# A change to a kernel

A Trainium2 kernel in raw Bass. Each change is traced through the code before it is run; then its result is given, and at the end why.

## The inputs

From the reference program:

~~~python
kernel_name = 'mk_prb_d1_jaxref_r4_4b138d'
~~~

The reference program's inputs, by name, type and shape:

~~~text
L0_attn_x: float32 [2, 4096, 512]
L0_attn_qk_w: float32 [512, 512]
L0_attn_vg_w: float32 [1024, 512]
L0_attn_o_w: float32 [512, 512]
L0_attn_a_w: float32 [16, 512]
L0_attn_b_w: float32 [16, 512]
L0_attn_b_bias: float32 [16]
L0_attn_beta_bias: float32 [16]
L0_attn_A_log: float32 [16]
L0_attn_dt_bias: float32 [16]
L0_attn_q_conv_w: float32 [256, 1, 4]
L0_attn_k_conv_w: float32 [256, 1, 4]
L0_attn_v_conv_w: float32 [512, 1, 4]
L0_ffn_gate_up_packed: int32 [2816, 64]
L0_ffn_gate_up_scales: float16 [4, 2816]
L0_ffn_down_packed: int32 [512, 176]
L0_ffn_down_scales: float16 [11, 512]
~~~

## The kernel

This version passes the check below. Parts that the changes do not touch are left out, as marked.

~~~python
from contextlib import ExitStack
import numpy as np
import concourse.bass as bass
from concourse import mybir
F32 = mybir.dt.float32
F16 = mybir.dt.float16
BF16 = mybir.dt.bfloat16
I32 = mybir.dt.int32
ALU = mybir.AluOpType
ACT = mybir.ActivationFunctionType
AX = mybir.AxisListType
P = 128
NB = 2
C = 512
KB = C // P
H, DK, DV = 16, 16, 32
# ... lines 17 to 22 stand in the diff
NQKV = 8
TAPS = 4
# ... lines 25 to 27 left out
class Counts:
    def __init__(self, nc, ctx, per, credit):
        self.nc, self.ctx, self.per, self.credit = nc, ctx, per, credit
        self.sems, self.now, self.looked_back = {}, {}, set()
        self.apart = (nc.sync, nc.gpsimd)
# ... lines 33 to 36 left out
    def totals(self):
        per = {}
        for (name, where, _), k in self.now.items():
            if where == "loop":
                per[name] = per.get(name, 0) + k
        return per, self.looked_back
class Pair:
    def __init__(self, cnt, base, off, where):
        self.cnt, self.base, self.off, self.where = cnt, base, off, where
# ... lines 46 to 52 left out
    def done(self, ins, name, n=1):
        ins.then_inc(self.cnt.sem(name), n)
        self.cnt.now[self.key(name)] = self.cnt.now.get(self.key(name), 0) + n
    def need(self, eng, name, k, back=0, apart=False):
        cnt = self.cnt
        if self.where == "prologue":
            eng.wait_ge(cnt.sem(name), k)
            return
        if back:
            cnt.looked_back.add(name)
        per = cnt.per.get(name, 1000)
        rest = (self.off - back) * per + k + (per if name in cnt.credit else 0)
        if cnt.per:
            assert k <= per and (rest >= 1 or isinstance(self.base, int)), (name, k, per, rest)
        if isinstance(self.base, int):
            eng.wait_ge(cnt.sem(name), max(self.base * per + rest, 1))
            return
        eng.wait_ge(cnt.sem(name), self.base * per + max(rest, 1))
        if apart or eng in cnt.apart:
            eng.sem_inc(cnt.sem("carrier"), 1)
    def own(self, eng, name, apart=False):
        self.need(eng, name, self.cnt.now[self.key(name)], apart=apart)
def build(nc, A, out, per, credit):
    NIT = A["x"].shape[1] // P
    scr_a = nc.dram_tensor("scr_a", (NB, NC, CH, H, CH), F32).ap()
    scr_t = nc.dram_tensor("scr_t", (NB, NC, H, CH, CH), F32).ap()
    with ExitStack() as ctx:
        cnt = Counts(nc, ctx, per, credit)
        def sb(name, shape, dt=F32):
            return ctx.enter_context(nc.sbuf_tensor(name, shape, dt))
        wqkv = sb("wqkv", [P, KB, NQKV * P])
# ... lines 84 to 86 left out
        wgu = sb("wgu", [P, KB, 2 * FI])
        wdn = sb("wdn", [P, FM, C])
        cw = sb("cw", [P, NQKV, TAPS])
        ident = sb("ident", [P, P])
        later = sb("later", [P, P])
        upto = sb("upto", [P, P])
# ... lines 93 to 99 stand in the diff
        bias = sb("bias", [P, 2, 2 * H])
        biasS = sb("biasS", [P, 2 * H])
        alog = sb("alog", [P, H])
        negA = sb("negA", [P, H])
        eps = sb("eps", [P, 4])
# ... lines 105 to 107 left out
        inner = sb("inner", [P, FM, NB * P])
        cin = inner[:, :, :].rearrange("p m t -> p (m t)")[:, 0:NQKV * NB * (P + TAPS - 1)].rearrange(
            "p (m b t) -> p m b t", m=NQKV, b=NB)
        halo = sb("halo", [P, NQKV, NB, TAPS - 1])
        qkv = sb("qkv", [P, NQKV, NB * P])
        R = sb("R", [P, NB, H, DV + DK])
        sq = sb("sq", [P, NB, C])
# ... lines 115 to 118 left out
        kt = sb("kt", [P, NB, H * DK])
        knq = sb("knq", [P, NHALF, 2, 2, P])
        kbT = sb("kbT", [P, NHALF, P])
        qtT = sb("qtT", [P, NB, NHALF, P])
# ... lines 123 to 136 stand in the diff
        zz = sb("zz", [P, NB, 2 * H])
        ee = sb("ee", [P, NB, 2 * H])
# ... lines 139 to 141 left out
        ex = sb("ex", [P, NB, 2 * H + NHALF * NC])
# ... lines 143 to 149 left out
        so = sb("so", [P, NB, H])
        ro = sb("ro", [P, NB, H])
        ys = sb("ys", [P, NB])
        yr = sb("yr", [P, NB])
        st = sb("st", [P, NB, 6])
# ... lines 155 to 166 stand in the diff
        for kb in range(KB):
            for q in range(4):
                dq.append((A["gup"][PW * kb:PW * (kb + 1), q * QC:(q + 1) * QC],
                           A["gus"][kb:kb + 1, q * QC:(q + 1) * QC], wgu[:, kb, q * QC:(q + 1) * QC], QC))
        for m in range(FM):
            dq.append((A["dnp"][PW * m:PW * (m + 1), :], A["dns"][m:m + 1, :], wdn[:, m, :], C))
        N_LOAD = 16
        block = ctx.enter_context(nc.Block())
        pro = Pair(cnt, 0, 0, "prologue")
        def run(eng, step):
            step(eng, None, Pair(cnt, 0, 0, "first"), True)
            with eng.Fori(0, NIT - 2) as it:
                t = Pair(cnt, it, 0, "loop")
                step(eng, t, t.next(), True)
            t = Pair(cnt, NIT - 2, 0, "peeled")
# ... lines 182 to 193 stand in the diff
                    n.done(eng.dma_start(xt[:, b, :], A["x"][b, bass.ds((n.number + 1) * P, P), :]), "xl", 16)
            if t:
# ... lines 196 to 201 left out
            n.need(eng, "outd", 16 * NB, back=1)
            for b in range(NB):
                n.done(eng.dma_start(obuf[:, b, :], A["x"][b, bass.ds(n.number * P, P), :]), "xr", 16)
            for b in range(NB):
# ... lines 206 to 208 left out
                for c in range(NC):
                    p0 = (b * NC + c) * H
                    n.done(eng.dma_start(la[p0:p0 + H, :, :], scr_a[b, c].rearrange("j h i -> h j i")), "Al", 16)
            n.need(eng, "T", 1)
# ... lines 213 to 223 stand in the diff
                             (upto[:, :], A["upto"]), (tri[:, :], A["tri"]),
                             (bdmask[:, :], A["bdmask"]), (inch[:, :], A["inch"]),
                             (par[:, :], A["par"]), (shift[:, :], A["shift"]),
                             (cw[:, :, :], A["cw"]),
                             (alog[:, :], A["alog"].broadcast_to([P, H])),
                             (bias[:, 0, :], A["bias1"].broadcast_to([P, 2 * H])),
                             (bias[:, 1, :], A["bias2"].broadcast_to([P, 2 * H])),
# ... lines 231 to 234 left out
                pro.done(eng.dma_start(dst, src), "c0", 16)
            for b in range(NB):
                pro.done(eng.dma_start(xt[:, b, :], A["x"][b, 0:P, :]), "pxl", 16)
            for i, (words, scales, _, w) in enumerate(dq):
                if i >= 2:
                    pro.need(eng, "dq", i - 1)
                for j in range(W):
                    pro.done(eng.dma_start(raw[i % 2][j:P:W, 0:w], words), f"dl{i % 2}", 16)
                pro.done(eng.dma_start(scl[i % 2][:, 0:w], scales.broadcast_to([P, w])), f"dl{i % 2}", 16)
            run(eng, sp_step)
        def pool_step(eng, t, n, more):
            if not n:
                return
            def masked_g(b):
                n.done(eng.tensor_tensor(gm[:, :, :], g[:, b, :].unsqueeze(2).broadcast_to([P, H, CH]),
                                         tri[:, :].unsqueeze(1).broadcast_to([P, H, CH]), ALU.mult), "gm")
            n.need(eng, "g", 1)
            n.need(eng, "S", NB * NC, back=1)
            masked_g(0)
            n.need(eng, "ow", NB, back=1)
            for b in range(NB):
                n.done(eng.tensor_copy(kqn[:, b, 0:H * DK].rearrange("p (h d) -> p h d", d=DK),
                                       g[:, b, :].unsqueeze(2).broadcast_to([P, H, DK])), "gx")
            n.need(eng, "L", 1)
# ... lines 259 to 265 stand in the diff
        @block.gpsimd
        def _(eng):
            for name in sorted(credit):
                eng.sem_inc(cnt.sem(name), per[name])
            pro.need(eng, "c0", 16 * N_LOAD)
            run(eng, pool_step)
        def rsqrt(eng, tile, out_, in_, bias_, name, scale=1.0):
            tile.done(eng.activation(out_, in_, ACT.Ln, bias=bias_, scale=scale), name)
            tile.own(eng, name)
            tile.done(eng.activation(out_, out_, ACT.Exp, scale=-0.5), name)
        def act_step(eng, t, n, more):
            def project(m):
                if not n:
                    return
                n.need(eng, "pj", m + 1)
                if m == 0:
                    n.need(eng, "yd", NB, back=1)
                n.done(eng.activation(cin[:, m, :, TAPS - 1:], PS[:, 4 + m % 2, 0:NB * P].rearrange(
                    "p (b t) -> p b t", b=NB), ACT.Copy), "pcp")
                n.own(eng, "pcp")
                if m == 0:
                    n.need(eng, "halo", 1)
                    n.need(eng, "vT", NB, back=1)
                n.done(eng.activation(qkv[:, m, :].rearrange("p (b t) -> p b t", b=NB), cin[:, m, :, 0:P],
                                      ACT.Copy, scale=cw[:, m, 0:1]), "tap0")
            def ffn(m):
                n.need(eng, "gu", m + 1)
                if m >= 2:
                    n.need(eng, "h", m - 1)
                else:
                    n.need(eng, "h", FM, back=1)
# ... lines 297 to 304 stand in the diff
                                          ACT.Copy), "Ycp")
                    t.done(eng.activation(u[b].rearrange("p (k h s) -> p k h s", k=2, h=HG), XW[:, :, :, 0:DV],
                                          ACT.Copy), "Xcp")
            if n:
                for b in range(NB):
                    n.need(eng, "xT", b + 1)
                    n.need(eng, "gu", FM, back=1)
                    n.done(eng.activation(xnT[:, :, b * P:(b + 1) * P],
                                          PS[:, 4 + b, :].rearrange("p (k t) -> p k t", k=KB), ACT.Copy), "xTcp")
            if t:
                for b in range(NB):
                    t.need(eng, "YT", b + 1)
                    t.need(eng, "ku", NB * NC, back=1)
                    t.done(eng.activation(YT[:, b, :, :].rearrange("p f t -> p (f t)"), PS[:, 6 + b, 0:NHALF * P],
                                          ACT.Copy), "YTcp")
            project(0)
            if n:
                n.need(eng, "zab", 1)
                n.done(eng.activation(ee[:, :, :], zz[:, :, :], ACT.Exp), "e1")
                n.own(eng, "e1")
                n.done(eng.activation(lnz[:, :, :], ee[:, :, 0:H], ACT.Ln, bias=1.0), "ln1")
# ... lines 326 to 342 stand in the diff
                return
            n.need(eng, "cum", NB)
            n.need(eng, "S", NB * NC, back=1)
            n.done(eng.activation(ex[:, :, :].rearrange("p b n -> p (b n)"), PS[:, 2, 0:NB * (2 * H + NHALF * NC)],
                                  ACT.Exp), "gexp")
# ... lines 348 to 354 stand in the diff
            n.need(eng, "go", 1)
            n.need(eng, "o2", NB, back=1)
# ... lines 357 to 359 left out
            n.need(eng, "cv", NQKV)
            n.done(eng.activation(qkv[:, 4:NQKV, :], qkv[:, 4:NQKV, :], ACT.Silu), "sil")
            for b in range(NB):
                n.need(eng, "qkT", b + 1)
                n.need(eng, "oT", b + 1, back=1)
# ... lines 365 to 377 stand in the diff
                    n.need(eng, "gram", b)
                else:
                    n.need(eng, "gram", NB, back=1)
                for e in range(2):
                    n.done(eng.activation(knq[:, :, e, :, :], PS[:, 6, :].rearrange("p (w f t) -> p f w t", w=2,
                                                                                    f=NHALF),
                                          ACT.Copy, scale=par[:, e:e + 1]), "kqcp")
                n.need(eng, "kbT", b + 1)
                n.done(eng.activation(kbT[:, :, :].rearrange("p f t -> p (f t)"), PS[:, 7, 0:NHALF * P], ACT.Copy),
                       "kbcp")
# ... lines 388 to 403 stand in the diff
                n.own(eng, "ysq")
                rsqrt(eng, n, yr[:, b:b + 1], ys[:, b:b + 1], eps[:, 2:3], "yr", scale=1.0 / C)
        @block.scalar
        def _(eng):
            pro.need(eng, "c0", 16 * N_LOAD)
            pro.done(eng.activation(negA[:, :], alog[:, :], ACT.Exp), "pA")
            pro.need(eng, "pmv", 1)
            rsqrt(eng, pro, rst[:, :], mv[:, :, 1], eps[:, 1:2], "prst")
            run(eng, act_step)
        def bc(ap, n):
            return ap.unsqueeze(len(ap.shape)).broadcast_to(list(ap.shape) + [n])
        def ln_stats(eng, tile, name):
            for b in range(NB):
                tile.done(eng.bn_stats(st[:, b, :], xt[:, b, :]), name + "st")
            tile.own(eng, name + "st", apart=True)
            for b in range(NB):
                tile.done(eng.bn_aggr(mv[:, b, :], st[:, b, :]), name if b == NB - 1 else name + "a")
        def ln_apply(eng, tile, name):
            for b in range(NB):
                tile.done(eng.tensor_scalar(xt[:, b, :], xt[:, b, :], mv[:, b, 0:1], rst[:, b:b + 1], ALU.subtract,
                                            ALU.mult), name)
        def dequantise(eng):
            for i, (_, _, dst, w) in enumerate(dq):
                pro.need(eng, f"dl{i % 2}", 16 * (W + 1) * (i // 2 + 1))
                def step(ins):
                    pro.done(ins, "dv")
                    pro.own(eng, "dv")
                nb, a, s, q = nib[:, 0:w], t_a[:, 0:w], t_s[:, 0:w], t_g[:, 0:w]
                step(eng.tensor_tensor(nb, raw[i % 2][:, 0:w], shift[:, 0:1].broadcast_to([P, w]),
                                       ALU.logical_shift_right))
                step(eng.tensor_scalar(nb, nb, 15, None, ALU.bitwise_and))
                step(eng.tensor_scalar(s, nb, 8.0, 8.0, ALU.is_ge, ALU.mult))
                step(eng.tensor_tensor(a, nb, s, ALU.subtract))
                step(eng.tensor_scalar(q, a, 4.0, 0.0, ALU.subtract, ALU.max))
                pro.done(eng.tensor_scalar(s, s, -0.125, 0.5, ALU.mult, ALU.add), "dv")
                step(eng.tensor_tensor(q, q, a, ALU.add))
                step(eng.tensor_scalar(a, a, 6.0, 0.0, ALU.subtract, ALU.max))
                step(eng.scalar_tensor_tensor(out=q, in0=a, scalar=2.0, in1=q, op0=ALU.mult, op1=ALU.add))
# ... lines 442 to 449 stand in the diff
                    return
                for k in range(1, TAPS):
                    for mm in (m, m + 1):
                        if k == 1:
                            n.need(eng, "tap0", mm + 1)
                        elif mm == m:
                            n.own(eng, "cva")
                        acc = qkv[:, mm, :].rearrange("p (b t) -> p b t", b=NB)
                        ins = eng.scalar_tensor_tensor(out=acc, in0=cin[:, mm, :, k:k + P], scalar=cw[:, mm, k:k + 1],
                                                       in1=acc, op0=ALU.mult, op1=ALU.add)
                        n.done(ins, "cv" if k == TAPS - 1 else "cva")
            def ffn(m):
                n.need(eng, "sg", m + 1)
                if m == 0:
                    n.own(eng, "halo2")
                n.done(eng.tensor_tensor(inner[:, m, :], sg[:, m % 2, :], PS[:, 4 + m % 2, NB * P:2 * NB * P],
# ... lines 466 to 485 stand in the diff
            if n:
                n.need(eng, "yd", NB, back=1)
                n.done(eng.tensor_copy(cin[:, :, :, 0:TAPS - 1], halo[:, :, :, :]), "halo")
                n.need(eng, "ab", 1)
                n.done(eng.tensor_tensor(z[:, :, :], PS[:, 6, 0:NB * 2 * H].rearrange("p (b n) -> p b n", b=NB),
                                         biasS[:, :].unsqueeze(1).broadcast_to([P, NB, 2 * H]), ALU.add), "z0")
                n.own(eng, "z0")
                n.done(eng.tensor_scalar(zz[:, :, :], z[:, :, :], -1.0, None, ALU.mult), "za")
                n.own(eng, "za")
# ... lines 495 to 498 left out
            if n:
# ... lines 500 to 503 left out
                n.own(eng, "g0")
                n.done(eng.tensor_tensor(g[:, :, :], g[:, :, :], negA[:, :].unsqueeze(1).broadcast_to([P, NB, H]),
                                         ALU.mult), "g0")
                n.own(eng, "b0")
                n.done(eng.reciprocal(bet[:, :, :], bet[:, :, :]), "b0")
                n.own(eng, "g0")
                n.done(eng.tensor_scalar(g[:, :, :], g[:, :, :], G_FLOOR, None, ALU.max), "g")
                n.own(eng, "b0")
                n.done(eng.tensor_scalar(bet[:, :, :], bet[:, :, :], 2.0, None, ALU.mult), "b0")
            for c in range(1, NC):
# ... lines 514 to 519 left out
            if t:
                for b in range(NB):
                    t.need(eng, "sqo", b + 1)
                    t.done(eng.tensor_reduce(so[:, b, :], sq[:, b, :].rearrange("p (h v) -> p h v", v=DV), AX.X,
# ... lines 524 to 540 stand in the diff
                    t.done(eng.tensor_tensor(obuf[:, b, :], obuf[:, b, :], PS[:, b, :], ALU.add), "of")
            if not n:
                return
            for b in range(NB):
# ... lines 545 to 552 stand in the diff
            n.done(eng.tensor_copy(cn[:, :, H:], rr[:, :, H:]), "cf")
            n.done(eng.tensor_tensor(ckb[:, :, :], rr[:, :, H:], bet[:, :, :], ALU.mult), "cf")
            n.done(eng.tensor_tensor(ckg[:, :, :], rr[:, :, H:], ex[:, :, 0:H], ALU.mult), "cf")
            n.own(eng, "cf")
            n.done(eng.tensor_tensor(cqg[:, :, :], cn[:, :, 0:H], ex[:, :, 0:H], ALU.mult), "cf")
            n.done(eng.tensor_tensor(ckt[:, :, :], ckb[:, :, :], ex[:, :, H:2 * H], ALU.mult), "cf")
            n.own(eng, "cf")
            for b in range(NB):
# ... lines 561 to 567 stand in the diff
                put(kbq[:, b, 0:C // 2].rearrange("p (h d) -> p h d", d=DK), pq[:, H:, :], ckb[:, b, :])
# ... lines 569 to 575 stand in the diff
                n.need(eng, "kbT", b + 1)
                def heads(ap):
                    return ap.rearrange("p (f g e i) -> p g f (e i)", f=NHALF, g=4, e=2)
                Gq = PS[:, 0:4, 0:4 * CH].rearrange("p g (f n) -> p g f n", f=NHALF)
                Gk = PS[:, 0:4, 4 * CH:8 * CH].rearrange("p g (f n) -> p g f n", f=NHALF)
                Db = D[:, b, :, :].rearrange("p h i -> p (h i)")
# ... lines 582 to 589 stand in the diff
                w, r = j + 1, CH - 1 - j
                if j:
                    n.own(eng, "su")
                pr = lp[:, 0:r * w].rearrange("p (c i) -> p c i", c=w)
                n.done(eng.tensor_tensor(pr, la[:, j, j + 1:].unsqueeze(1).broadcast_to([P, w, r]),
                                         bc(lt[:, 0:w, j], r), ALU.mult), "su")
                n.own(eng, "su")
                tail = lt[:, 0:w, j + 1:]
                n.done(eng.tensor_tensor(tail, tail, pr, ALU.subtract), "T" if j == CH - 2 else "su")
                if j % 4 == 3 and nf < FM:
                    ffn(nf)
                    nf += 1
            while nf < FM:
                ffn(nf)
                nf += 1
            if more:
                n.need(eng, "xl", 16 * NB)
                ln_stats(eng, n, "mv")
# ... lines 608 to 615 stand in the diff
        def _(eng):
# ... lines 617 to 623 stand in the diff
            pro.own(eng, "pn")
            pro.done(eng.tensor_scalar(negm[:, :], tri[:, :], 1.0, 30000.0, ALU.subtract, ALU.mult), "pn")
            pro.need(eng, "pA", 1)
            pro.done(eng.tensor_scalar(negA[:, :], negA[:, :], -1.0, None, ALU.mult), "pn")
            pro.need(eng, "pxl", 16 * NB)
            ln_stats(eng, pro, "pmv")
# ... lines 630 to 635 stand in the diff
                    return
                if m < 2:
                    n.need(eng, "xTcp", NB)
                else:
                    n.need(eng, "pcp", m - 1)
                for kb in range(KB):
                    ins = eng.matmul(PS[:, 4 + m % 2, 0:NB * P], wqkv[:, kb, m * P:(m + 1) * P], xnT[:, kb, :],
                                     start=(kb == 0), stop=(kb == KB - 1))
                n.done(ins, "pj")
            def ffn(m):
                if m < 2:
                    n.need(eng, "pcp", NQKV)
                else:
                    n.need(eng, "h", m - 1)
                if n.where == "first" and m == 0:
                    pro.need(eng, "dq", 4 * KB)
                for w in range(2):
                    for kb in range(KB):
                        ins = eng.matmul(PS[:, 4 + m % 2, w * NB * P:(w + 1) * NB * P],
                                         wgu[:, kb, w * FI + m * P:w * FI + (m + 1) * P], xnT[:, kb, :],
# ... lines 656 to 670 stand in the diff
                    if n.where == "first":
                        pro.need(eng, "pxn", b + 1)
                    else:
                        n.need(eng, "xn", b + 1, back=1)
# ... lines 675 to 678 left out
            if t:
                for b in range(NB):
                    t.need(eng, "Ycp", b + 1)
                    for f in range(NHALF):
                        ins = eng.transpose(PS[:, 6 + b, f * P:(f + 1) * P], Y[:, b, f * P:(f + 1) * P], ident[:, :])
                    t.done(ins, "YT")
            if n:
                n.need(eng, "xTcp", NB)
                if t:
                    t.need(eng, "YTcp", 1)
# ... lines 689 to 693 left out
            project(0)
            for c in range(NC):
                s = slice(c * CH, (c + 1) * CH)
# ... lines 697 to 744 stand in the diff
                        ins = eng.matmul(PS[:, b, :], oT[b][:, kb, :], wo[:, kb, :], start=(kb == 0),
                                         stop=(kb == KB - 1))
# ... lines 747 to 749 left out
            def log_decay(b):
                n.need(eng, "z0", 1)
# ... lines 752 to 754 left out
                n.done(eng.matmul(PS[:, 6 + b, :], identb[:, :], negm[:, :].unsqueeze(1).broadcast_to([P, H, CH]),
# ... lines 756 to 765 left out
            for b in range(NB):
                o = b * (2 * H + NHALF * NC)
                eng.matmul(PS[:, 2, o:o + H], upto[:, :], g[:, b, :], start=True, stop=True)
                eng.matmul(PS[:, 2, o + H:o + 2 * H], later[:, :], g[:, b, :], start=True, stop=True)
                for f in range(NHALF):
                    o2 = o + 2 * H + f * NC
                    ins = eng.matmul(PS[:, 2, o2:o2 + NC], kqn[:, b, f * P:(f + 1) * P], inch[:, :], start=True,
# ... lines 773 to 776 left out
            for b in range(NB):
                n.need(eng, "sil", 1)
                n.need(eng, "D", b + 1)
# ... lines 780 to 782 left out
            for b in range(NB):
                n.need(eng, "sil", 2)
                n.need(eng, "of", b + 1, back=1)
# ... lines 786 to 793 stand in the diff
                    n.need(eng, "kqcp", 2 * b)
                    n.need(eng, "kbcp", 2 * b)
                for m in range(4):
                    ins = eng.transpose(PS[:, 6, m * P:(m + 1) * P], kqn[:, b, m * P:(m + 1) * P], ident[:, :])
                n.done(ins, "kqT")
# ... lines 799 to 805 stand in the diff
                    n.need(eng, "vcp", NB, apart=True)
                    n.need(eng, "gs", NB, apart=True)
                else:
                    n.need(eng, "AP", b, apart=True)
                for f in range(NHALF):
                    for c in range(NC):
                        s = slice(c * CH, (c + 1) * CH)
                        for e in range(2):
                            for q in range(4):
                                r = slice(q * 32, (q + 1) * 32)
                                o = PS[s, q, 0:8 * CH].rearrange("p (w n i) -> p w n i", w=2, i=CH)[:, :, 2 * f + e, :]
# ... lines 817 to 829 stand in the diff
        @block.tensor
        def _(eng):
            pro.need(eng, "c0", 16 * N_LOAD)
            pro.need(eng, "pz", 6)
            pro.need(eng, "pn", 4)
            run(eng, pe_step)
    return cnt.totals()
def _constants():
    t = np.arange(P)
    same = (t[:, None] // CH) == (t[None, :] // CH)
    f = np.float32
    hd = t // DK
    return {
        "ident": np.eye(P, dtype=f),
# ... lines 844 to 850 stand in the diff
    }
def _layout(inp):
    a = {k: np.asarray(v) for k, v in inp.items()}
    x = a["L0_attn_x"]
    cwt = np.concatenate([a["L0_attn_q_conv_w"], a["L0_attn_k_conv_w"], a["L0_attn_v_conv_w"]])[:, 0, :]
    vg = a["L0_attn_vg_w"]
    z = np.zeros(H, np.float32)
    return {
        "x": x,
        "wqkv": np.concatenate([a["L0_attn_qk_w"], vg[:C]]).T,
        "wg": vg[C:].T,
        "wab": np.concatenate([a["L0_attn_a_w"], a["L0_attn_b_w"]]).T,
        "wo": a["L0_attn_o_w"].T,
        "cw": cwt.reshape(NQKV, P, TAPS).transpose(1, 0, 2),
        "alog": a["L0_attn_A_log"][None, :],
        "bias1": np.concatenate([a["L0_attn_dt_bias"], a["L0_attn_b_bias"]])[None, :],
        "bias2": np.concatenate([z, a["L0_attn_beta_bias"]])[None, :],
# ... lines 868 to 872 left out
def _program(nc, arrays, per, credit=()):
# ... lines 874 to 882 left out
    per, credit = _program(bacc.Bacc("TRN2", target_bir_lowering=False, num_devices=1), arrays, {})
# ... lines 884 to 887 left out
~~~

## The check

Each version is built for the chip and then run in the instruction-level simulator with its race detector on. The run must end, and the outputs must be finite and agree with the reference within bounds. A version can fail by a data race, a semaphore race, a deadlock, NaN or inf, wrong values, a read of memory that it has not written, or a refusal by the build. The simulator fills memory that was never written with NaN and refuses most reads of bytes that still belong to an earlier tile.

## Change 1, to the kernel above

~~~diff
--- before.py
+++ after.py
@@ -17,6 +17,8 @@
 HG = 8
 NHALF = H // HG
 CH = 32
+NR = 4
+PV = 2 * DV
 NC = P // CH
 FI = 1408
 FM = FI // P
@@ -93,7 +95,7 @@
         tri = sb("tri", [P, CH])
         negm = sb("negm", [P, CH], BF16)
         identb = sb("identb", [P, P], BF16)
-        bdmask = sb("bdmask", [P, HG * DV])
+        bdmask = sb("bdmask", [P, PV])
         inch = sb("inch", [P, NC])
         par = sb("par", [P, 2])
         shift = sb("shift", [P, 1], I32)
@@ -123,14 +125,15 @@
         work = sb("work", [P, C])
         gm = work[:, :].rearrange("p (h i) -> p h i", h=H)
         lp = work
-        tmp = work[:, :].rearrange("p (f n) -> p f n", f=NHALF)
+        tmp = work[:, 0:NHALF * PV].rearrange("p (f n) -> p f n", f=NHALF)
         D = sb("D", [P, NB, H, CH])
         la = sb("la", [P, CH, CH])
         lt = sb("lt", [P, CH, CH])
-        bd = sb("bd", [P, NB, H, P])
+        stage = sb("stage", [P, 5 * (FI // 2)])
+        tT = stage[:, 0:NB * H * CH].rearrange("p (b h i) -> p b h i", b=NB, h=H)
         Y = sb("Y", [P, NB, H * DK])
         YT = sb("YT", [P, NB, NHALF, P])
-        S = sb("S", [P, NB, NHALF, HG * DV])
+        S = sb("S", [P, NC, NB, NHALF, PV])
         gs = sb("gs", [P, NB, C])
         sg = sb("sg", [P, 2, NB * P])
         z = sb("z", [P, NB, 2 * H])
@@ -155,12 +158,16 @@
         mv = sb("mv", [P, NB, 2])
         rst = sb("rst", [P, NB])
         PS = ctx.enter_context(nc.psum_tensor("PS", [P, 8, 512], F32))
+        def paired(w, b):
+            o = (w * NB + b) * NHALF * PV
+            return PS[:, 0:NR, o:o + NHALF * PV].rearrange("p r (f n) -> p f r n", f=NHALF)
+        def by_pair(ap):
+            return ap.rearrange("p (f r n) -> p f r n", f=NHALF, r=NR)
         QC = FI // 2
-        bdf = bd[:, :, :, :].rearrange("p b h t -> p (b h t)")
-        raw = [bdf[:, i * QC:(i + 1) * QC].bitcast(I32) for i in range(2)]
-        nib = bdf[:, 2 * QC:3 * QC].bitcast(I32)
-        t_s = bdf[:, 3 * QC:4 * QC]
-        t_a = bdf[:, 4 * QC:5 * QC]
+        raw = [stage[:, i * QC:(i + 1) * QC].bitcast(I32) for i in range(2)]
+        nib = stage[:, 2 * QC:3 * QC].bitcast(I32)
+        t_s = stage[:, 3 * QC:4 * QC]
+        t_a = stage[:, 4 * QC:5 * QC]
         scl = [la[:, :, :].rearrange("p j i -> p (j i)").bitcast(F16)[:, i * QC:(i + 1) * QC] for i in range(2)]
         t_g = lt[:, :, :].rearrange("p j i -> p (j i)")[:, 0:QC]
         dq = []
@@ -182,12 +189,6 @@
             step(eng, t, t.next(), False)
             step(eng, Pair(cnt, NIT - 1, 0, "last"), None, False)
         def sp_step(eng, t, n, more):
-            if t:
-                for b in range(NB):
-                    t.need(eng, "X", b + 1)
-                    for c in range(NC):
-                        s = slice(c * CH, (c + 1) * CH)
-                        t.done(eng.dma_start(bd[s, b, :, s], D[s, b, :, :]), "Pbd", 16)
             if more:
                 n.need(eng, "xT", NB)
                 for b in range(NB):
@@ -213,11 +214,11 @@
             n.done(eng.dma_start(scr_t[:, :, :, :, :].rearrange("b c h j i -> (b c h) (j i)"),
                                  lt[:, :, :].rearrange("p j i -> p (j i)")), "Tw", 16)
             n.need(eng, "Tw", 16)
-            n.need(eng, "Pu", NB, back=1)
+            n.need(eng, "X", 1, back=1)
             for b in range(NB):
                 for c in range(NC):
                     s = slice(c * CH, (c + 1) * CH)
-                    n.done(eng.dma_start(bd[s, b, :, s], scr_t[b, c].rearrange("h j i -> j h i")), "Tbd", 16)
+                    n.done(eng.dma_start(tT[s, b, :, :], scr_t[b, c].rearrange("h j i -> j h i")), "Ttok", 16)
         @block.sync
         def _(eng):
             for dst, src in ((ident[:, :], A["ident"]), (later[:, :], A["later"]),
@@ -259,7 +260,7 @@
             masked_g(1)
             n.need(eng, "Tw", 16, back=1)
             if n.where == "first":
-                pro.need(eng, "bd0", 1)
+                pro.need(eng, "dq", len(dq))
             n.done(eng.memset(lt[:, :, :], 0.0), "lt0")
             n.own(eng, "lt0")
             n.done(eng.memset(lt[:, :, :].rearrange("p j i -> p (j i)")[:, 0:CH * CH:CH + 1], 1.0), "lt0")
@@ -297,8 +298,8 @@
                 n.done(eng.activation(sg[:, m % 2, :], PS[:, 4 + m % 2, 0:NB * P], ACT.Silu), "sg")
             if t:
                 t.need(eng, "Aw", 16 * NB)
-                for b in range(NB):
-                    t.need(eng, "X", b + 1)
+                t.need(eng, "X", 1)
+                for b in range(NB):
                     XW = PS[:, 2 * b:2 * b + 2, 0:HG * (DV + DK)].rearrange("p k (h s) -> p k h s", h=HG)
                     t.need(eng, "YT", b + 1, back=1)
                     t.done(eng.activation(Y[:, b, :].rearrange("p (k h s) -> p k h s", k=2, h=HG), XW[:, :, :, DV:],
@@ -326,17 +327,20 @@
             for m in range(1, 5):
                 project(m)
             if t:
-                for b in range(NB):
-                    t.need(eng, "Pu", b + 1)
-                    t.done(eng.activation(sq[:, b, :], PS[:, 2 + b, :], ACT.Square), "sqo")
+                t.need(eng, "Pu", 1)
+                for b in range(NB):
+                    t.done(eng.activation(by_pair(sq[:, b, :]), paired(1, b), ACT.Square), "sqo")
             project(5)
             if t:
-                for b in range(NB):
-                    t.need(eng, "so", b + 1)
-                    rsqrt(eng, t, ro[:, b, :], so[:, b, :], eps[:, 3:4], "ro", scale=1.0 / DV)
-            for b in range(NB):
-                project(6 + b)
-                if t:
+                t.need(eng, "so", NB)
+                rsqrt(eng, t, ro[:, :, :], so[:, :, :], eps[:, 3:4], "ro", scale=1.0 / DV)
+            for m in range(6, NQKV):
+                project(m)
+            if n:
+                ffn(0)
+                ffn(1)
+            if t:
+                for b in range(NB):
                     t.need(eng, "oT", b + 1)
                     t.done(eng.activation(oT[b].rearrange("p k t -> p (k t)"), PS[:, 6 + b, :], ACT.Copy), "oTcp")
             if not n:
@@ -348,7 +352,7 @@
             for b in range(NB):
                 n.need(eng, "L", b + 1)
                 if b == 0:
-                    n.need(eng, "Pbd", 16 * NB * NC, back=1)
+                    n.need(eng, "Pu", 1, back=1)
                 n.done(eng.activation(D[:, b, :, :].rearrange("p h i -> p (h i)"), PS[:, 6 + b, :], ACT.Exp), "D")
             n.need(eng, "cv", 4)
             n.done(eng.activation(qkv[:, 0:4, :], qkv[:, 0:4, :], ACT.Silu), "sil")
@@ -365,13 +369,12 @@
                 n.done(eng.activation(sq[:, b, :], PS[:, 6 + b, :], ACT.Square), "sq")
             for b in range(NB):
                 n.need(eng, "vT", b + 1)
-                n.need(eng, "X", b + 1, back=1)
+                n.need(eng, "X", 1, back=1)
                 n.done(eng.activation(R[:, b, :, 0:DV], PS[:, b, :].rearrange("p (h v) -> p h v", h=H), ACT.Copy),
                        "vcp")
             n.need(eng, "ss", NB)
             rsqrt(eng, n, rr[:, :, :], ss[:, :, :], eps[:, 0:1], "rk")
-            ffn(0)
-            ffn(1)
+            ffn(2)
             for b in range(NB):
                 n.need(eng, "kqT", b + 1)
                 if b:
@@ -388,16 +391,16 @@
                 n.need(eng, "ku", NB * NC, back=1)
                 n.done(eng.activation(qtT[:, b, :, :].rearrange("p f t -> p (f t)"), PS[:, 7, NHALF * P:2 * NHALF * P],
                                       ACT.Copy), "kbcp")
-                ffn(2 + b)
-            for m in range(4, FM):
+                ffn(3 + b)
+            for m in range(5, FM):
                 ffn(m)
             if more:
                 n.need(eng, "mv", 1)
                 rsqrt(eng, n, rst[:, :], mv[:, :, 1], eps[:, 1:2], "rst")
             n.need(eng, "gram", NB)
-            for b in range(NB):
-                n.need(eng, "yd", b + 1)
-                if b:
+            for i, b in enumerate((1, 0)):
+                n.need(eng, "yd", i + 1)
+                if i:
                     n.own(eng, "ysq")
                 n.done(eng.activation(knq[:, :, :, :, :].rearrange("p f e w t -> p (f e w t)")[:, 0:C],
                                       PS[:, 4 + b, :], ACT.Square, accum_out=ys[:, b:b + 1]), "ysq")
@@ -442,8 +445,6 @@
                 step(eng.tensor_tensor(q, q, s, ALU.mult))
                 pro.done(eng.tensor_tensor(dst, q, scl[i % 2][:, 0:w], ALU.mult), "dq")
                 pro.own(eng, "dq")
-            pro.done(eng.memset(bdf[:, :], 0.0), "bd0")
-            pro.own(eng, "bd0")
         def dve_step(eng, t, n, more):
             def conv(m):
                 if not n:
@@ -466,20 +467,23 @@
                                          ALU.mult), "h")
             def u_rows(c):
                 s = slice(c * CH, (c + 1) * CH)
-                for b in range(NB):
-                    t.need(eng, "YS", NB * c + b + 1)
-                    t.need(eng, "Xcp", b + 1)
-                    t.done(eng.tensor_tensor(u[b][s, :], u[b][s, :], PS[s, b, :], ALU.subtract), "u")
+                t.need(eng, "YS", c + 1)
+                t.need(eng, "Xcp", NB)
+                for b in range(NB):
+                    ub = by_pair(u[b][s, :])
+                    t.done(eng.tensor_tensor(ub, ub, paired(0, b)[s], ALU.subtract), "u")
             def state(c):
                 for b in range(NB):
                     t.need(eng, "ku", NB * c + b + 1)
-                    t.done(eng.tensor_tensor(tmp[:, :, :], PS[:, b, :].rearrange("p (f n) -> p f n", f=NHALF),
-                                             bdmask[:, :].unsqueeze(1).broadcast_to([P, NHALF, HG * DV]), ALU.mult),
+                    t.done(eng.tensor_tensor(tmp[:, :, :], PS[:, 6 + b, 0:NHALF * PV].rearrange("p (f n) -> p f n",
+                                                                                              f=NHALF),
+                                             bdmask[:, :].unsqueeze(1).broadcast_to([P, NHALF, PV]), ALU.mult),
                            "tm")
                     t.own(eng, "tm")
                     for f in range(NHALF):
                         k = 2 * H + f * NC + c
-                        ins = eng.scalar_tensor_tensor(out=S[:, b, f, :], in0=S[:, b, f, :], scalar=ex[:, b, k:k + 1],
+                        ins = eng.scalar_tensor_tensor(out=S[:, (c + 1) % NC, b, f, :], in0=S[:, c, b, f, :],
+                                                       scalar=ex[:, b, k:k + 1],
                                                        in1=tmp[:, f, :], op0=ALU.mult, op1=ALU.add)
                         t.done(ins, "S" if f == NHALF - 1 else "S0")
                     t.own(eng, "S")
@@ -524,17 +528,25 @@
                                              ALU.add), "so")
             conv(4)
             if t:
-                for b in range(NB):
-                    t.need(eng, "ro", 2 * (b + 1))
-                    oh = sq[:, b, :].rearrange("p (h v) -> p h v", v=DV)
-                    t.done(eng.tensor_tensor(oh, PS[:, 2 + b, :].rearrange("p (h v) -> p h v", v=DV),
-                                             bc(ro[:, b, :], DV), ALU.mult), "o1")
+                t.need(eng, "ro", 2)
+                for b in range(NB):
+                    for f in range(NHALF):
+                        hs = slice(f * HG, (f + 1) * HG)
+                        oh = sq[:, b, hs.start * DV:hs.stop * DV].rearrange("p (r e v) -> p r e v", r=NR, e=2)
+                        rb = bc(ro[:, b, hs].rearrange("p (r e) -> p r e", e=2), DV)
+                        ins = eng.tensor_tensor(oh, PS[:, 0:NR, (NB + b) * NHALF * PV + f * PV:][:, :, 0:PV].rearrange(
+                            "p r (e v) -> p r e v", e=2), rb, ALU.mult)
+                        t.done(ins, "o1" if f == NHALF - 1 else "o1a")
                     t.own(eng, "o1")
                     t.need(eng, "gs", NB)
                     t.done(eng.tensor_tensor(sq[:, b, :], sq[:, b, :], gs[:, b, :], ALU.mult), "o2")
             conv(6)
+            if n and n.where == "first":
+                dequantise(eng)
             if n:
                 n.done(eng.tensor_copy(halo[:, :, :, :], cin[:, :, :, P:]), "halo2")
+                ffn(0)
+                ffn(1)
             if t:
                 for b in range(NB):
                     t.need(eng, "ow", b + 1)
@@ -545,8 +557,6 @@
                 n.need(eng, "sq", b + 1)
                 n.done(eng.tensor_reduce(ss[:, b, :], sq[:, b, :].rearrange("p (h d) -> p h d", d=DK), AX.X,
                                          ALU.add), "ss")
-            if n.where == "first":
-                dequantise(eng)
             n.need(eng, "rk", 2)
             n.need(eng, "gexp", 1)
             n.done(eng.tensor_scalar(cn[:, :, 0:H], rr[:, :, 0:H], float(DK) ** -0.5, None, ALU.mult), "cf")
@@ -561,7 +571,7 @@
                 pq = PS[:, 6 + b, :].rearrange("p (h d) -> p h d", d=DK)
                 if b == 0:
                     n.need(eng, "Aw", 16 * NB, back=1)
-                    n.need(eng, "Pu", NB, back=1)
+                    n.need(eng, "Pu", 1, back=1)
                 def put(dst, src, coef, name="pr"):
                     n.done(eng.tensor_tensor(dst, src, bc(coef, DK), ALU.mult), name)
                 put(kqn[:, b, :].rearrange("p (h d) -> p h d", d=DK), pq, cn[:, b, :])
@@ -569,7 +579,7 @@
                 put(kbq[:, b, C // 2:].rearrange("p (h d) -> p h d", d=DK), pq[:, 0:H, :], cqg[:, b, :])
                 put(kt[:, b, :].rearrange("p (h d) -> p h d", d=DK), pq[:, H:, :], ckt[:, b, :])
                 put(R[:, b, :, DV:], pq[:, H:, :], ckg[:, b, :], "prod")
-                ffn(b)
+            ffn(2)
             for b in range(NB):
                 n.need(eng, "gram", b + 1)
                 n.need(eng, "D", b + 1)
@@ -582,8 +592,10 @@
                 n.done(eng.tensor_tensor(heads(kbq[:, b, :]), Gk, heads(Db), ALU.mult), "A")
                 n.own(eng, "A")
                 n.done(eng.tensor_tensor(heads(Db), Gq, heads(Db), ALU.mult), "AP")
-                ffn(2 + b)
-            nf = 4
+                ffn(3 + b)
+            ffn(5)
+            ffn(6)
+            nf = 7
             n.need(eng, "lt0", 2)
             n.need(eng, "Al", 16 * NB * NC)
             for j in range(CH - 1):
@@ -608,8 +620,8 @@
                 n.need(eng, "rst", 2)
                 ln_apply(eng, n, "xn")
             n.need(eng, "xr", 16 * NB)
-            for b in range(NB):
-                n.need(eng, "yr", 2 * (b + 1))
+            for i, b in enumerate((1, 0)):
+                n.need(eng, "yr", 2 * (i + 1))
                 n.done(eng.scalar_tensor_tensor(out=obuf[:, b, :], in0=PS[:, 4 + b, :], scalar=yr[:, b:b + 1],
                                                 in1=obuf[:, b, :], op0=ALU.mult, op1=ALU.add), "yo")
         @block.vector
@@ -617,7 +629,7 @@
             for i, v in enumerate((1e-6, 1e-5, 1e-6, float(np.finfo(np.float32).eps))):
                 pro.done(eng.memset(eps[:, i:i + 1], v), "pz")
             pro.done(eng.memset(halo[:, :, :, :], 0.0), "pz")
-            pro.done(eng.memset(S[:, :, :, :], 0.0), "pz")
+            pro.done(eng.memset(S[:, :, :, :, :], 0.0), "pz")
             pro.need(eng, "c0", 16 * N_LOAD)
             pro.done(eng.tensor_copy(identb[:, :], ident[:, :]), "pn")
             pro.done(eng.tensor_tensor(biasS[:, :], bias[:, 0, :], bias[:, 1, :], ALU.add), "pn")
@@ -630,6 +642,14 @@
             pro.need(eng, "prst", 2)
             ln_apply(eng, pro, "pxn")
             run(eng, dve_step)
+        def times_state(eng, w, rows, b, c):
+            s = slice(c * CH, (c + 1) * CH)
+            for f in range(NHALF):
+                for r in range(NR):
+                    q = slice(r * 32, (r + 1) * 32)
+                    ins = eng.matmul(paired(w, b)[s, f, r, :], rows[q, b, f, s], S[q, c, b, f, :],
+                                     start=(w + b + f == 0), stop=(w == 0), skip_group_check=True)
+            return ins
         def pe_step(eng, t, n, more):
             def project(m):
                 if not n:
@@ -656,15 +676,17 @@
                                          start=(kb == 0), stop=(kb == KB - 1))
                 n.done(ins, "gu")
             if t:
-                for b in range(NB):
-                    t.need(eng, "Tbd", 16 * NB * NC)
-                    if b == 0:
-                        t.need(eng, "AP", NB)
-                    for h in range(H):
-                        w = DV + DK
-                        ins = eng.matmul(PS[:, 2 * b + h // HG, (h % HG) * w:(h % HG + 1) * w], bd[:, b, h, :],
-                                         R[:, b, h, :], start=True, stop=True)
-                    t.done(ins, "X")
+                t.need(eng, "Ttok", 16 * NB * NC, apart=True)
+                t.need(eng, "AP", NB, apart=True)
+                w = DV + DK
+                for k in range(NR):
+                    for hh in range(HG):
+                        for r in range(NR):
+                            b, h, c = r // NHALF, (r % NHALF) * HG + hh, (r - k) % NC
+                            s = slice(c * CH, (c + 1) * CH)
+                            ins = eng.matmul(PS[s, r, hh * w:(hh + 1) * w], tT[s, b, h, :], R[s, b, h, :],
+                                             start=True, stop=True, skip_group_check=True)
+                t.done(ins, "X")
             if n:
                 n.need(eng, "yo", NB, back=1)
                 for b in range(NB):
@@ -697,48 +719,58 @@
                 if t:
                     for b in range(NB):
                         if c:
-                            t.need(eng, "S", NB * (c - 1) + b + 1)
+                            t.need(eng, "S", NB * (c - 1) + b + 1, apart=True)
                         else:
-                            t.need(eng, "YTcp", b + 1)
-                            t.need(eng, "Xcp", NB)
-                        for f in range(NHALF):
-                            ins = eng.matmul(PS[s, b, f * HG * DV:(f + 1) * HG * DV], YT[:, b, f, s], S[:, b, f, :],
-                                             start=True, stop=True, skip_group_check=True)
-                        t.done(ins, "YS")
-                    for b in range(NB):
-                        for f in range(NHALF):
-                            eng.matmul(PS[s, 2 + b, f * HG * DV:(f + 1) * HG * DV], qtT[:, b, f, s], S[:, b, f, :],
-                                       start=(f == 0), stop=False, skip_group_check=True)
+                            t.need(eng, "YTcp", b + 1, apart=True)
+                            t.need(eng, "Xcp", NB, apart=True)
+                        ins = times_state(eng, 0, YT, b, c)
+                    t.done(ins, "YS")
+                    if c:
+                        for b in range(NB):
+                            times_state(eng, 1, qtT, b, c - 1)
                 project(c + 1)
                 if t:
                     for b in range(NB):
-                        t.need(eng, "u", NB * c + b + 1)
+                        t.need(eng, "u", NB * c + b + 1, apart=True)
+                        if n and c + b == 0:
+                            n.need(eng, "z0", 1, apart=True)
                         for f in range(NHALF):
-                            ins = eng.matmul(PS[:, b, f * HG * DV:(f + 1) * HG * DV], kt[s, b, f * P:(f + 1) * P],
-                                             u[b][s, f * HG * DV:(f + 1) * HG * DV], start=True, stop=True,
-                                             skip_group_check=True)
+                            for r in range(NR):
+                                ins = eng.matmul(PS[r * 32:(r + 1) * 32, 6 + b, f * PV:(f + 1) * PV],
+                                                 kt[s, b, f * P + r * 32:f * P + (r + 1) * 32],
+                                                 u[b][s, (f * NR + r) * PV:(f * NR + r + 1) * PV], start=True,
+                                                 stop=True, skip_group_check=True)
                         t.done(ins, "ku")
             if t:
                 for b in range(NB):
-                    t.need(eng, "Pbd", 16 * NB * NC)
-                    for h in range(H):
-                        ins = eng.matmul(PS[:, 2 + b, h * DV:(h + 1) * DV], bd[:, b, h, :],
-                                         u[b][:, h * DV:(h + 1) * DV], start=False, stop=(h == H - 1),
-                                         skip_group_check=True)
-                    t.done(ins, "Pu")
+                    times_state(eng, 1, qtT, b, NC - 1)
+                for b in range(NB):
+                    for k in range(NR):
+                        for f in range(NHALF):
+                            for e in range(2):
+                                for r in range(NR):
+                                    h, c = f * HG + 2 * r + e, (r - k) % NC
+                                    s = slice(c * CH, (c + 1) * CH)
+                                    ins = eng.matmul(paired(1, b)[s, f, r, e * DV:(e + 1) * DV], D[s, b, h, :],
+                                                     u[b][s, h * DV:(h + 1) * DV], start=False,
+                                                     stop=True, skip_group_check=True)
+                t.done(ins, "Pu")
             project(5)
-            for b in range(NB):
-                project(6 + b)
-                if t:
+            for m in range(6, NQKV):
+                project(m)
+            if n:
+                ffn(0)
+                ffn(1)
+            if t:
+                t.need(eng, "S", NB * NC)
+                for b in range(NB):
                     t.need(eng, "o2", b + 1)
-                    if n and b == 0:
-                        n.need(eng, "z0", 1)
                     for m in range(KB):
                         ins = eng.transpose(PS[:, 6 + b, m * P:(m + 1) * P], sq[:, b, m * P:(m + 1) * P],
                                             ident[:, :])
                     t.done(ins, "oT")
             if t:
-                t.need(eng, "S", NB * NC)
+                t.need(eng, "o2", NB)
                 for b in range(NB):
                     t.need(eng, "oTcp", b + 1)
                     for kb in range(KB):
@@ -786,8 +818,7 @@
                 for m in range(4):
                     ins = eng.transpose(PS[:, b, m * P:(m + 1) * P], qkv[:, 4 + m, b * P:(b + 1) * P], ident[:, :])
                 n.done(ins, "vT")
-            ffn(0)
-            ffn(1)
+            ffn(2)
             for b in range(NB):
                 n.need(eng, "prod", NB)
                 if b:
@@ -799,7 +830,7 @@
                 for m in range(4):
                     ins = eng.transpose(PS[:, 7, m * P:(m + 1) * P], kbq[:, b, m * P:(m + 1) * P], ident[:, :])
                 n.done(ins, "kbT")
-                ffn(2 + b)
+                ffn(3 + b)
                 n.need(eng, "kqcp", 2 * (b + 1), apart=True)
                 n.need(eng, "kbcp", 2 * (b + 1), apart=True)
                 if b == 0:
@@ -817,13 +848,14 @@
                                 ins = eng.matmul(o, kbT[r, f, s], knq[r, f, e, :, s], start=True, stop=True,
                                                  skip_group_check=True)
                 n.done(ins, "gram")
-            for m in range(4, FM):
+            for m in range(5, FM):
                 ffn(m)
-            n.need(eng, "h", FM)
             if n.where == "first":
                 pro.need(eng, "dq", len(dq))
-            for b in range(NB):
+            for b in (1, 0):
                 for m in range(FM):
+                    if b == 1 and m in (0, FM - 1):
+                        n.need(eng, "h", FM - 1 if m == 0 else FM)
                     ins = eng.matmul(PS[:, 4 + b, :], inner[:, m, b * P:(b + 1) * P], wdn[:, m, :],
                                      start=(m == 0), stop=(m == FM - 1))
                 n.done(ins, "yd")
@@ -844,7 +876,7 @@
         "later": (same & (t[:, None] > t[None, :])).astype(f),
         "upto": (same & (t[:, None] <= t[None, :])).astype(f),
         "tri": ((t[:, None] % CH) <= np.arange(CH)[None, :]).astype(f),
-        "bdmask": (hd[:, None] == np.arange(HG * DV)[None, :] // DV).astype(f),
+        "bdmask": ((hd[:, None] % 2) == np.arange(PV)[None, :] // DV).astype(f),
         "inch": ((t[:, None] // CH) == np.arange(NC)[None, :]).astype(f),
         "par": ((hd[:, None] % 2) == np.arange(2)[None, :]).astype(f),
         "shift": ((t[:, None] % W) * 4).astype(np.int32),
~~~

### Trace

1. Hunks in order.
- Constants `NR = 4`, `PV = 64`; `bdmask` becomes [P,64]; `tmp` is 128 columns of `work`.
- `bd` becomes `stage` (3520 floats), with view `tT`; `S` gains an NC dimension; new `paired` and `by_pair`; `raw`, `nib`, `t_s`, `t_a` move to `stage`.
- SP loses `Pbd`; `Tbd` becomes `Ttok`, guarded by `X` back. Pool waits `dq` instead of `bd0`.
- ACT: `X` and `Pu` counts become 1; `sqo` reads banks 0-3; one `ro` pair; `ffn(0)`, `ffn(1)` move up; `yd` is taken in order 1,0.
- DVE: `u_rows`, `state`, `o1`, the place of `dequantise`, the ffn places and the `yo` order change.
- PE: `times_state`, tiled X, ku into banks 6/7, tiled Pu, extra waits, `yd` order. Constant `bdmask` changes.

2. Space and shapes. `S` was 2·2·256 floats and is 4·2·2·64 = 1024, the same. `bd` held 4096 floats, `stage` 3520, so it shrinks. `tT` needs 1024 of 3520. Every quadrant of `tT` is written by the eight `Ttok` DMAs (16·NB·NC = 128). The `pz` count stays 4+1+1 = 6.

3. Head mapping. `paired(w,b)` has offset (2w+b)·128; the largest is 384, ending at 512. Head h = 8f+2r+e: rows r·32 of `YT` half f hold heads 2r and 2r+1, and `u` column (4f+r)·64 is head 8f+2r. `bdmask` compares `hd % 2` with column//32. For ku, out partitions r·32 come from `kt` columns f·128+r·32, against the same `u` pair. These agree. `o1` uses (NB+b)·128+f·64, the same as `paired(1,b)`, and `rb` is [P,4,2,32], matching `oh`. Operands have three free dims at most there, and DVE has one PSUM input.

4. Is the accumulate state right? For chunk c, `start=(w + b + f == 0)` is true at w=b=f=0 for each r, clearing bank r in quadrant c only. The other w=0 groups find clear bits and overwrite. w=1 for chunk c-1 runs after the w=0 work of chunk c: quadrant c-1 was cleared one chunk earlier and columns 256-511 are still clear, so it overwrites. The `D` matmuls use `start=False` and add. For c=3 the w=1 part follows the last ku. No later start touches those quadrants before `Pu`.

5. Row tiles in a shared bank. The Trainium skill's PSUM page says different row tiles must not write one bank × quadrant together. `times_state`: row tile r to bank r. X: c=(r-k)%4, row tile c writes quadrant c of bank r; at k=0 to k=1 bank r changes row tile but also quadrant. ku: row tile c only, and chunk c+1 waits for `S`. Pu: quadrant 3 of bank 0 is written by row tile 0 in `times_state`, then by row tile 3 at k=1. Sixteen matmuls of k=0 lie between, four on each row tile, and MATMULs complete in order, so an actual overlap looks excluded by spacing, though no wait stands there. This stays as a residual risk.

6. DVE against PE in banks 0-3. After `YS` rises, `u_rows(c)` reads quadrant c while PE may write w=1 into quadrant c-1 of the same banks. The PSUM page reports different quadrants of one bank as clean. At chunk 3 the final `times_state` to quadrant 3 follows `u` 7 and 8. `times_state` at c=0 waits `Xcp` NB, so ACT has left the banks.

7. Banks 6/7. ku at c=0,b=0 overwrites the `ab` result in bank 6; the added `n.need(eng, "z0", 1, apart=True)` covers it. `YTcp` was awaited for both b. `oT` transposes come after `t.need(eng, "S", NB * NC)`, by which time `tm` has read. `wo` writes banks 0 and 1 after `o2` NB.

8. S slots. c=0 reads S[0] and writes S[1]; c=1 reads S[1] for w=0 and S[0] for w=1; c=3 writes S[0], after ku(3), which is issued after all readers of S[0]. The final w=1 reads S[3], rewritten only at chunk 2 of the next step, beyond PE's next `X`. That closes.

9. `qtT` is now read after the last ku, yet its writer waits only `ku` back. Earlier in the same act_step ACT executes `t.need(eng, "Pu", 1)`, and `t` is that back step, so the reads are finished. `kt` is written by DVE after `Pu` back, `D` by ACT after `Pu` back, `R` values after `X` back.

10. Counters. `YS` is one per chunk and waited as c+1; `u` remains 2 per chunk. `X` and `Pu` are waited as 1 in every printed place. `ro` gives 2 and is waited as 2; `so` NB. Credits come from `looked_back`, so `X` receives 1 and the first `Ttok` wait is met.

11. First step: can `dequantise` deadlock? SP sits in its prologue loading `dl` pieces and needs `dq`. DVE reaches `dequantise` after `conv(6)`, needing only ACT and PE work, with x from `pxl`. PE `ffn(0)` waits for `dq` 16, and DVE runs `dequantise` before its own `ffn(0)`. Pool holds `memset(lt)` until `dq` 27, guarding `t_g`. `tT` over `raw` is loaded after `T`, later on DVE. No cycle.

12. Steady ffn order. PE runs 0,1 after project 7 (`pcp` 8, given by ACT before its ffn). ACT gives `sg` 1,2 before waiting for `oT`; DVE's `ffn(0)` follows `o2`, so PE's `oT` is not blocked. PE `ffn(2)` needs `h` 1. `ffn(3)` needs `h` 2, and `ffn(4)` needs `h` 3, which DVE gives before waiting for gram. `ffn(5)`, `ffn(6)` precede the T loop; j=3,7,11,15 take 7..10. `inner` overlays `cin`: `ffn(0)` owns `halo2`, behind all convs.

13. `yd` order. Bank 5 is started at `h` 10, meaning `ffn(9)` has left it; `inner[10]` is read at m=10 after `h` 11; bank 4 comes afterwards. ACT and DVE both use (1,0) with counts i+1 and 2(i+1).

14. `scr_t` reuse: the next `Tw` follows `T`, which follows gram on PE, which followed PE's `Ttok` wait. Aliases of `u`, `oT` lie in left-out lines; the printed waits chain `Pu`→`sqo`→`ro`→`o2`→`oT`.

15. Weighing. No certain fault appears. The riskiest new access is row tile 3 writing quadrant 3 of bank 0 in the Pu block after row tile 0, closed only by in-order MATMULs and the k=0 pass; next is PE w=1 beside `u_rows`, closed by distinct quadrants. The forecast is a pass, with a data race as the main alternative.

Verdict before the run: it passes the check (chance of passing: 76 in 100).

### Result

The version failed with a data race.

~~~text
PsumBankConflict: PSUM bank conflict (core 0): PE WRITE(PS) and the earlier PE WRITE(PS) both use PSUM bank 0, partitions 96-127, and nothing orders them: the earlier instruction is PE instruction #695 and engine PE is only synchronized with PE instructions through #646. PSUM collision: two Tensor Engine matmuls from different row tiles (stationary operands at SBUF partitions 0 and 96, tiling mode 32x32) write the same PSUM bank quadrant (partitions 96-127 and 96-127) without ordering. The PE array runs different row tiles of one tiling mode concurrently; on trn2 this is NRT error 1004 (PSUM_COLLISION) at 4 or more fp32 columns per matmul and silently wrong sums at 1-2 columns.
Prior Instruction I-3947 :  PE Matmult out=[dt.float32@PS_set+393664:[[4096, 32], [1, 64]]] in=[dt.float32@S_set+960:[[1024, 32], [1, 64]], dt.float32@qtT_set+480:[[512, 32], [1, 32]]] start_tensor_calc=False stop_tensor_calc=False tile_size=(32, 32) tile_position=(0, 96) 
Current Instruction I-3967 :  PE Matmult out=[dt.float32@PS_set+393472:[[4096, 32], [1, 32]]] in=[dt.float32@kbq_set+98304:[[1024, 32], [1, 32]], dt.float32@D_set+98304:[[1024, 32], [1, 32]]] start_tensor_calc=False stop_tensor_calc=True tile_size=(32, 32) tile_position=(96, 96) 
~~~

## Trying a fix

Step 5 named this pair and left it unwaited: I-3947, `times_state` at tile_position (0, 96), against I-3967, the k=1 `D` matmul at (96, 96), both in bank 0, partitions 96-127. PE is synchronized only through #646, before #695. A completion wait between them is owed.

~~~diff
--- before.py
+++ after.py
@@ -744,5 +744,7 @@
             if t:
                 for b in range(NB):
-                    times_state(eng, 1, qtT, b, NC - 1)
+                    ins = times_state(eng, 1, qtT, b, NC - 1)
+                t.done(ins, "qS")
+                t.own(eng, "qS", apart=True)
                 for b in range(NB):
                     for k in range(NR):
~~~

MATMULs complete in order, so waiting for the last `times_state` matmul also covers the chunk 2 part in quadrant 2. Inside the `D` loop each quadrant keeps one row tile. The new count `qS` is one per step, raised before its own wait, so it cannot deadlock, and nobody looks back at it, so it gets no credit. The main risk is a second fault the first one hid, in the moved feed-forward work or the left-out aliases. Chance of passing: 80 in 100.

The patched version passed the check.

The run confirms that the race is gone and that nothing behind it fails the check; the patched version was not run on a chip. The `qS` wait cures the fault by ordering the final `times_state` writes before the `D` matmuls. It gives up the overlap of those two groups on PE and keeps the whole of change 1. The printed code shows no other place to mend.

## Why change 1 failed

The deciding rule, in the Trainium skill's PSUM page and in the message, is that different row tiles of one tiling mode must not write one bank × quadrant without synchronisation. Before the change these matmuls contracted all 128 rows (`qtT[:, b, f, s]`, `bd[:, b, h, :]`), so no differing row tiles met there.

The page measured error 1004 for such writes that overlap. Whether writes 19 matmuls apart still overlap on a chip is not settled.

The trace in hindsight. Step 5 found the right pair of accesses and wrote that "no wait stands there". It then excused it: "MATMULs complete in order, so an actual overlap looks excluded by spacing". Distance was assumed to count as ordering. The PSUM page leaves synchronisation between row tiles to software, and the added `apart=True` waits before X, `times_state` and ku showed where the code supplies it; the Pu loop had none.

Step 5's sixteen is right for k=0 alone; three more `times_state` matmuls make 19. In quadrant 3 the same conflict stands at bank 1 (k=2) and bank 2 (k=3), since `(r - k) % NC` reaches 3 there; in that quadrant only bank 3 keeps its row tile. Step 5 also missed quadrant 2: the w=1 writes of chunk 2 are issued after the last `YS`, so the `u` waits do not cover them, and Pu writes quadrant 2 of banks 0, 1 and 3 from row tile 2 with no wait on them. The one `qS` wait covers all of these.

Step 15 called the risk "closed only by in-order MATMULs", which the check does not count as order between row tiles, and ranked it below a pass. Its second risk, PE w=1 beside `u_rows`, uses different quadrants and remains in the patched version, which passed.

To carry over. When 128-row matmuls are split into 32-row tiles, list for each PSUM bank and quadrant which row tile writes it, loop by loop; where the row tile changes within one tiling mode, require a wait that covers the completion of the earlier write, or an explicit drain, before the later one is issued, and do not accept the number of matmuls between them as order.
